# Last batch's second-half MLP accumulation moved from `acc` to one score PSUM bank per row tile

A Trainium2 kernel in raw Bass, reviewed for correctness before it was run.

## The reference

~~~python
import numpy as np
import jax
import jax.numpy as jnp
def _softmax(x, axis=-1):
    return jax.nn.softmax(x, axis=axis)
def _gelu(x):
    return jax.nn.gelu(x, approximate=True)
def _silu(x):
    return jax.nn.silu(x)
def _sigmoid(x):
    return jax.nn.sigmoid(x)
def _layernorm(x, axis=-1, eps=1e-05):
    m = jnp.mean(x, axis=axis, keepdims=True)
    v = jnp.var(x, axis=axis, keepdims=True)
    return (x - m) / jnp.sqrt(v + eps)
def _scatter_add(tgt, idx, src, axis=0):
    return tgt.at[idx].add(src)
def _segment_sum(src, seg, n):
    return jax.ops.segment_sum(src, seg, n)
kernel_name = 'mk_adaln_d1_jaxref_r4_e0b12a'
def setup_inputs(seed: int=0):
    np.random.seed(seed)
    _w = jnp.asarray
    def _L0_attn_setup():
        import jax, jax.numpy as jnp
        import numpy as np
        key = jax.random.key(seed)
        k1, k2, k3 = jax.random.split(key, 3)
        N, S, D = (8, 512, 256)
        x = jax.random.normal(k1, (N, S, D), dtype=jnp.float32)
        std = np.sqrt(2.0 / D).astype(np.float32)
        w_lhs = jax.random.normal(k2, (1, 1, D), dtype=jnp.float32) * std
        w_rhs = jax.random.normal(k3, (1, 1, D), dtype=jnp.float32) * std
        return {'x': x, 'w_lhs': w_lhs, 'w_rhs': w_rhs}
    _L0_attn_in = _L0_attn_setup()
    def _L0_ffn_setup():
        import jax, jax.numpy as jnp
        import numpy as np
        HIDDEN = 256
        INTER = 1024
        key = jax.random.key(seed)
        k1, k2, k3, k4, k5 = jax.random.split(key, 5)
        hidden_states = jax.random.normal(k1, (4, 512, HIDDEN), dtype=jnp.float32)
        W1 = jax.random.normal(k2, (HIDDEN, INTER), dtype=jnp.float32) * (1.0 / np.sqrt(HIDDEN))
        b1 = jax.random.normal(k3, (INTER,), dtype=jnp.float32) * 0.02
        W2 = jax.random.normal(k4, (INTER, HIDDEN), dtype=jnp.float32) * (1.0 / np.sqrt(INTER))
        b2 = jax.random.normal(k5, (HIDDEN,), dtype=jnp.float32) * 0.02
        return {'hidden_states': hidden_states, 'W1': W1, 'b1': b1, 'W2': W2, 'b2': b2}
    _L0_ffn_in = _L0_ffn_setup()
    _L0_c = _w((lambda *s: np.random.randn(*s).astype(np.float32) * 0.05)(8, 256))
    _L0_wmod = _w((lambda *s: np.random.randn(*s).astype(np.float32) * 0.05)(256, 6 * 256) * 256 ** (-0.5))
    _d = {'L0_attn_x': _L0_attn_in['x'], 'L0_attn_w_lhs': _L0_attn_in['w_lhs'], 'L0_attn_w_rhs': _L0_attn_in['w_rhs'], 'L0_ffn_W1': _L0_ffn_in['W1'], 'L0_ffn_b1': _L0_ffn_in['b1'], 'L0_ffn_W2': _L0_ffn_in['W2'], 'L0_ffn_b2': _L0_ffn_in['b2'], 'L0_c': _L0_c, 'L0_wmod': _L0_wmod}
    _x0 = _d['L0_attn_x']
    _d['L0_attn_x'] = jax.random.normal(jax.random.fold_in(jax.random.key(seed), 1), (8, 1024, 256), dtype=_x0.dtype)
    del _x0
    return _d
def reference(L0_attn_x, L0_attn_w_lhs, L0_attn_w_rhs, L0_ffn_W1, L0_ffn_b1, L0_ffn_W2, L0_ffn_b2, L0_c, L0_wmod):
    def _L0_attn_ref(x, w_lhs, w_rhs):
        import jax, jax.numpy as jnp
        import numpy as np
        lhs = x * w_lhs
        rhs = x * w_rhs
        scores = jnp.einsum('nsd,ntd->nst', lhs, rhs)
        attn = jax.nn.softmax(scores, axis=2)
        return jnp.einsum('nst,ntd->nsd', attn, x)
    def _L0_ffn_ref(hidden_states, W1, b1, W2, b2):
        import jax, jax.numpy as jnp
        import numpy as np
        HIDDEN = 256
        INTER = 1024
        h = jax.nn.relu(jnp.einsum('bsh,hi->bsi', hidden_states, W1) + b1)
        return jnp.einsum('bsi,ih->bsh', h, W2) + b2
    x = L0_attn_x
    mod = (_silu(L0_c) @ L0_wmod).reshape(L0_c.shape[0], 6, 1, -1)
    sa, ca, ga, sb, cb, gb = (mod[:, 0], mod[:, 1], mod[:, 2], mod[:, 3], mod[:, 4], mod[:, 5])
    ga = (2 * (ga >= 0) - 1) * jnp.maximum(jnp.abs(ga), 0.25)
    gb = (2 * (gb >= 0) - 1) * jnp.maximum(jnp.abs(gb), 0.25)
    h = _layernorm(x, axis=-1) * (1 + ca) + sa
    x = x + ga * _L0_attn_ref(h, L0_attn_w_lhs, L0_attn_w_rhs)
    h = _layernorm(x, axis=-1) * (1 + cb) + sb
    x = x + gb * _L0_ffn_ref(h, L0_ffn_W1, L0_ffn_b1, L0_ffn_W2, L0_ffn_b2)
    return x
_drawn_inputs = setup_inputs
def setup_inputs(seed=0):
    import zlib
    import numpy as np
    out = dict(_drawn_inputs(seed))
    spreads = {}
    factors = {'L0_attn_w_lhs': 8.0, 'L0_attn_w_rhs': 8.0, 'L0_ffn_b1': 8.0, 'L0_ffn_b2': 8.0}
    for name, (base, spread) in spreads.items():
        noise = np.random.default_rng([zlib.crc32(name.encode()), seed]).standard_normal(out[name].shape)
        drawn = base * np.exp(spread * noise) if base else spread * noise
        out[name] = jnp.asarray(drawn.astype(out[name].dtype))
    for name, factor in factors.items():
        out[name] = (out[name] * factor).astype(out[name].dtype)
    return out
~~~

## The kernel before

This version failed with a data race:

~~~text
PsumBankConflict: PSUM bank conflict (core 0): DVE READ(acc) and the earlier PE WRITE(acc) both use PSUM bank 6, partitions 0-31, and nothing orders them: the earlier instruction is PE instruction #4467 and engine DVE is only synchronized with PE instructions through #4461. Two engines may not access one 2048-byte PSUM bank within the same 32-partition quadrant at the same time, reads included and whether or not their bytes overlap (here partitions 0-127 on PE and 0-127 on DVE): the bank is one single-ported RAM per partition and the hardware does not arbitrate. On trn2 the NEFF runs to completion and NRT reports TRAINIUM_NC_ERROR_TYPE_PSUM_COLLISION (NRT_EXEC_COMPLETED_WITH_ERR, code 1004), a colliding read can return corrupted data and a colliding Activation or DVE write is mostly dropped; measured for every pairing of a PE write, an Activation read or write and a DVE read or write in one block, clean across quadrants and across banks. Order the two with a semaphore wait, or put them on different banks. (neuron-cc's scheduler fences such pairs, in a pass concourse does not run; Tile serializes the accesses to each PSUM bank.)
Prior Instruction I-3035 :  PE Matmult out=[dt.float32@acc_set+256:[[1024, 128], [1, 256]]] in=[dt.float32r@W2hi_set+1792:[[2048, 128], [1, 256]], dt.float32r@hid_lo_set+128:[[1536, 128], [1, 128]]] start_tensor_calc=False stop_tensor_calc=True tile_size=(128, 128) tile_position=(0, 0)  update:S[tile_done]++1
[cut]
~~~

Parts that the change does not touch are left out, as marked.

~~~python
from contextlib import ExitStack
import concourse.bass as bass
from concourse import mybir
F32 = mybir.dt.float32
F32R = mybir.dt.float32r
ALU = mybir.AluOpType
ACT = mybir.ActivationFunctionType
AX = mybir.AxisListType
P = 128
EPS = 1e-5
BEFORE_STEPS = {
    "pe": """
        MA.0+ T0.0+ MF.1+ MF.0+ T0.1+ SA.0+
    """,
    "act": """
        MA.0+ T0.0+ T0.1+
    """,
    "dve": """
        L1.0+ SI.0+ N0.0+ L1.1+ T0.0+ N0.1+ T0.1+
    """,
    "pool": """
        L1.0+ N0.0+ L1.1+ N0.1+
# ... lines 23 to 26 left out
FIRST_STEPS = {
# ... lines 28 to 46 left out
SECOND_STEPS = {
# ... lines 48 to 71 left out
STEPS = {
# ... lines 73 to 96 left out
LAST_STEPS = {
# ... lines 98 to 119 left out
AFTER_STEPS = {
# ... lines 121 to 165 left out
def block_kernel(nc, x, w_lhs, w_rhs, W1, b1, W2, b2, cT, wmod, out):
    NB, ROWS, D = x.shape
    FF = W1.shape[1]
    T = ROWS // P
    DK = D // P
    FT = FF // P
    HR = ROWS // 2
    HT = T // 2
    QP = 32
    Q = P // QP
    RING = 3
    VW = D + 2
    assert T == 8 and DK == 2 and FT == 8 and HR == 512 and NB >= 4
    NF = 2 * FT
    first_col = [P * j for j in range(T)]
    first_col[3], first_col[7] = 2 * P, 6 * P
    PH = phases(NB)
    x_rows = x.rearrange("b (h t p) d -> b h p t d", p=P, h=2)
    out_rows = out.rearrange("b (h t p) d -> b h p t d", p=P, h=2)
    mod_rows = nc.dram_tensor("mod_rows", [NB, 4, D], F32, kind="Internal").ap()
    score_blocks = nc.dram_tensor("score_blocks", [2, P, Q * 2 * P], F32, kind="Internal").ap()
    block_rows = nc.dram_tensor("block_rows", [P, D * HT], F32, kind="Internal").ap()
    with ExitStack() as ctx:
        sb = lambda name, shape, dt=F32: ctx.enter_context(nc.sbuf_tensor(name, shape, dt))
        psum = lambda name, shape: ctx.enter_context(nc.psum_tensor(name, shape, F32))
        sem = lambda name: ctx.enter_context(nc.semaphore(name))
# ... lines 192 to 197 left out
        mod_a, mod_b = sb("mod_a", [P, 2 * DK]), sb("mod_b", [P, 2 * DK])
        attn_mod, gb_b2, gb_all = sb("attn_mod", [P, 2, D]), sb("gb_b2", [P, D]), sb("gb_all", [P, D])
        S = sb("S", [P, T, ROWS])
        with nc.sbuf_tensor("W1_sb", [P, DK, FF], F32) as W1_sb, nc.sbuf_tensor("W2_sb", [P, FT, D], F32) as W2_sb:
            pass
        with nc.sbuf_tensor("stage", [P, 2, Q, HT, 2, QP], F32) as stage, nc.sbuf_tensor("between", [P, 2, T, P], F32), \
                nc.sbuf_tensor("lower", [P, 2, Q, HT, 2, QP], F32) as lower:
            pass
        Phi, Plo = sb("Phi", [P, RING, T, P], F32R), sb("Plo", [P, RING, T, P], F32R)
        with nc.sbuf_tensor("L_first", [P, DK, ROWS], F32) as L_first, nc.sbuf_tensor("R_first", [P, DK, ROWS], F32) as R_first:
# ... lines 208 to 210 left out
        with nc.sbuf_tensor("V_unsplit", [P, T, 2 * VW], F32) as V_unsplit:
            V_first = V_unsplit[:, :, VW:2 * VW]
        V = sb("V", [P, T, 2 * VW], F32R)
        x_cur = sb("x_cur", [P, T, D])
        x_mlp = sb("x_mlp", [P, T, D])
        ln_v, ln_t = sb("ln_v", [P, HT, D]), sb("ln_t", [P, HT, D])
        blocks = sb("blocks", [P, DK * Q * HT * QP])
        by_chunk = blocks[:].rearrange("p (q k t r) -> p k t q r", q=Q, t=HT, r=QP)
        by_feature = blocks[:].rearrange("p (i k t r) -> p k t i r", i=Q, t=HT, r=QP)
        featT = sb("featT", [P, DK, HR])
        hid = sb("hid", [P, 2, HR])
        hid_hi, hid_lo = sb("hid_hi", [P, RING, HR], F32R), sb("hid_lo", [P, RING, HR], F32R)
        h2hi, h2lo = sb("h2hi", [P, DK, ROWS], F32R), sb("h2lo", [P, DK, ROWS], F32R)
        stats, stats1 = sb("stats", [P, HT, 6]), sb("stats1", [P, HT, 6])
# ... lines 225 to 227 left out
        row_max, left_max = sb("row_max", [P, T]), sb("left_max", [P, HT])
        inv_sum = sb("inv_sum", [P, 1])
        mod_l, mod_r = sb("mod_l", [P, 2 * DK]), sb("mod_r", [P, 2 * DK])
        wmod_a = S[:, 7, :].rearrange("p (k n) -> p k n", k=DK)
        wmod_b = x_mlp[:].rearrange("p (k m) d -> p k (m d)", k=DK)
        cT_sb = hid[:, 0, 0:DK * NB].rearrange("p (k b) -> p k b", b=NB)
        siluT = hid[:, 0, 64:64 + DK * NB].rearrange("p (k b) -> p k b", b=NB)
        sig = hid[:, 1, 0:DK * NB].rearrange("p (k b) -> p k b", b=NB)
        sig1 = hid[:, 1, 64:64 + DK * NB].rearrange("p (k b) -> p k b", b=NB)
        sig2 = hid[:, 1, 128:128 + DK * NB].rearrange("p (k b) -> p k b", b=NB)
        signs = hid[:, 1, 256:256 + 2 * DK * NB].rearrange("p (m k b) -> p m k b", m=2, k=DK)
        mags = hid[:, 1, 320:320 + 2 * DK * NB].rearrange("p (m k b) -> p m k b", m=2, k=DK)
        row_cols = hid[:, 0, 256:256 + NB * 4 * DK]
        by_batch = hid[0:NB * 4 * DK, 0, 384:384 + P]
        score = [psum("score0", [P, ROWS]), psum("score1", [P, ROWS])]
        col = [psum("col0", [P, HR]), psum("col1", [P, HR])]
        acc = psum("acc", [P, 2, 2, D])
        mod_a_ps = score[1][:, 0:2 * DK * NB]
        mod_b_ps = acc[:, 0, 0, 0:4 * DK * NB]
        by_batch_ps = acc[0:NB * 4 * DK, 1, 0, 0:P]
        max_ps = score[1]
        featT_ps = [[col[0][:], col[1][:]], [score[1][:, 0:HR], score[1][:, HR:ROWS]]]
        first_max = [col[0], col[1]]
        first_turn = [score[1][:, 0:HR], score[1][:, HR:ROWS]]
        av_ps = [score[0][:, 0:VW], score[0][:, HR:HR + VW]]
        c_in, scale_in, bias_in = sem("c_in"), sem("scale_in"), sem("bias_in")
        wmod_a_in, wmod_b_in, w_in = sem("wmod_a_in"), sem("wmod_b_in"), sem("w_in")
        mods_stored = sem("mods_stored")
        ln1_in = sem("ln1_in")
        x_in = [sem("x_in0"), sem("x_in1")]
        attn_mod_in, gb_b2_in, gb_in = sem("attn_mod_in"), sem("gb_b2_in"), sem("gb_in")
        stored = [sem("stored0"), sem("stored1")]
        passed = sem("passed")
        const_ready, pool_const = sem("const_ready"), sem("pool_const")
        silu_step, sig_step = sem("silu_step"), sem("sig_step")
        modT_mm, mod_mm, mod_step = sem("modT_mm"), sem("mod_mm"), sem("mod_step")
        row_cols_ready = sem("row_cols_ready")
        modT_ready, mods_ready = sem("modT_ready"), sem("mods_ready")
        w_hi_ready, w_ready = sem("w_hi_ready"), sem("w_ready")
        scores_done, scores_read = sem("scores_done"), sem("scores_read")
        max_done, left_done, max_ready = sem("max_done"), sem("left_done"), sem("max_ready")
        stage_done, stage_stored, scores_turned = sem("stage_done"), sem("stage_stored"), sem("scores_turned")
        sub_done, exp_done, phi_done, plo_done = sem("sub_done"), sem("exp_done"), sem("phi_done"), sem("plo_done")
        sub_upper, exp_upper = sem("sub_upper"), sem("exp_upper")
        v_first = [sem("v_first0"), sem("v_first1")]
        featT_done, l_ready, r_ready = sem("featT_done"), sem("l_ready"), sem("r_ready")
        blocks_done, blocks_stored, turned, feat_mod = sem("blocks_done"), sem("blocks_stored"), sem("turned"), sem("feat_mod")
        mod_l_ready, mod_r_ready = sem("mod_l_ready"), sem("mod_r_ready")
        av_done, av_read, inv_ready = sem("av_done"), sem("av_read"), sem("inv_ready")
        av_scaled, x2_stats, x2_mv = sem("av_scaled"), sem("x2_stats"), sem("x2_mv")
        xc_done, xg_done = sem("xc_done"), sem("xg_done")
# ... lines 279 to 285 left out
        acc_first_done, acc_done, acc_mul, out_done = sem("acc_first_done"), sem("acc_done"), sem("acc_mul"), sem("out_done")
        last_lo_done, tile_done, tile_mul, tile_out = sem("last_lo_done"), sem("tile_done"), sem("tile_mul"), sem("tile_out")
        def wait(eng, semaphore, value):
            if not (isinstance(value, int) and value <= 0):
                eng.wait_ge(semaphore, value)
        def wait_apart(eng, semaphore, value):
            eng.wait_ge(semaphore, value)
            eng.sem_inc(passed, 1)
        def over_batches(eng, part):
# ... lines 295 to 299 left out
            part(NB - 1, PH["last"])
            part(NB, PH["after"])
        block = ctx.enter_context(nc.Block())
        @block.sync
        def _(sp):
# ... lines 305 to 330 left out
            def part(b, ph):
                f = b - 1
                for kind, n in ph.steps["sp"]:
                    if kind == "AM":
                        if ph is PH["second"]:
                            sp.wait_ge(av_read, T)
                        else:
                            wait(sp, xc_done, T // 2 * b)
                        sp.dma_start(attn_mod[:].rearrange("p a d -> p (a d)"),
                                     mod_rows[b, 0:2, :].rearrange("a d -> (a d)").partition_broadcast(P)).then_inc(attn_mod_in, 16)
                    elif kind == "GA":
                        sp.dma_start(gb_all[:], mod_rows[f, 2, :].partition_broadcast(P)).then_inc(gb_in, 16)
                    elif kind == "GB":
                        sp.dma_start(gb_b2[:], mod_rows[b, 3, :].partition_broadcast(P)).then_inc(gb_b2_in, 16)
# ... lines 345 to 366 left out
                    elif kind == "X0":
                        sp.wait_ge(xg_done, T // 2 * b + 2)
                        if ph is PH["first"]:
                            sp.wait_ge(ln2_done, 1)
                        sp.dma_start(x_cur[:, 0:HT, :], x_rows[b + 1, 0]).then_inc(x_in[0], 16)
# ... lines 372 to 377 left out
                    elif kind == "O1":
                        if ph is PH["after"]:
                            sp.wait_ge(tile_out, 2)
                        else:
# ... lines 382 to 388 left out
            part(NB - 1, PH["last"])
            part(NB, PH["after"])
            sp.wait_ge(stored[0], 16 * NB)
            sp.wait_ge(stored[1], 32 * NB + 32)
        @block.tensor
        def _(pe):
            def wmod_part(kk, m, start, width):
                staged, at = (wmod_a, m * D) if m < 2 else (wmod_b, (m - 2) * D)
                return staged[:, kk, at + start:at + start + width]
            def keep_busy(count):
                for _ in range(count):
                    nc.tensor.matmul(score[0][:, 0:P], ident[:], ident[:], start=True, stop=True)
            def modulation_by_feature(part, modT, spare):
                for k in range(DK):
                    for kk in range(DK):
                        last = nc.tensor.matmul(modT[:, k * NB:(k + 1) * NB], wmod_part(kk, part, k * P, P), siluT[:, kk, :],
                                                start=(kk == 0), stop=(kk == DK - 1))
                    keep_busy(spare)
                return last
            def part(b, ph):
                f = b - 1
                def second_layer(i):
                    slot, it = i % RING, i % FT
                    pe.wait_ge(hid_hi_done, NF * f + i + 1)
                    if i == 0:
                        pe.wait_ge(xg_done, T // 2 * f + T // 2)
                    elif it == 0:
                        pe.wait_ge(out_done, 4 * f + 2)
                    for tiles in [range(HT)] if it < FT - 1 else [range(0, 2), range(2, HT)]:
                        for t in tiles:
                            o, hi = acc[:, t // 2, t % 2, :], hid_hi[:, slot, t * P:(t + 1) * P]
                            nc.tensor.matmul(o, hi, W2hi[:, it, :], start=(it == 0 and t % 2 == 0), stop=False, skip_group_check=True)
                            nc.tensor.matmul(o, hi, W2lo[:, it, :], start=False, stop=False, skip_group_check=True)
                        if tiles[0] == 0:
                            pe.wait_ge(hid_lo_done, NF * f + i + 1)
                        for t in tiles:
                            o, lo = acc[:, t // 2, t % 2, :], hid_lo[:, slot, t * P:(t + 1) * P]
                            last = nc.tensor.matmul(o, lo, W2hi[:, it, :], start=False, stop=(it == FT - 1), skip_group_check=True)
                        if tiles[-1] == 1:
                            last.then_inc(acc_first_done, 1)
                    last.then_inc(acc_done, 1)
                for kind, n in ph.steps["pe"]:
                    if kind == "SC":
                        if ph is PH["first"] and n == 0:
                            pe.wait_ge(l_ready, 2 * DK)
                            pe.wait_ge(r_ready, 2 * DK)
                        elif n == 0:
                            pe.wait_ge(feat_done, DK * (ph.turn_base(b) - 1))
                            pe.wait_ge(av_read, T * b - 1)
                        elif ph is PH["first"] and n == 1:
                            pe.wait_ge(modT_ready, 2)
                        elif n == 1:
                            pe.wait_ge(sub_done, T * b)
                            if ph is PH["second"]:
                                pe.wait_ge(feat_mod, DK * ph.turn_base(b))
                        else:
                            pe.wait_ge(scores_read, T * b + n - 1)
                        at = first_col[n]
                        left = 0 if n < HT or ph is PH["first"] else HR
                        for lo_col in range(left, ROWS, HR):
                            start_col = max(at, lo_col)
                            width = lo_col + HR - start_col
                            if width <= 0:
                                continue
                            if ph is PH["first"] and n == 0 and lo_col == 0:
                                continue
                            if n == 0 and lo_col == HR:
                                wait(pe, av_read, T * b)
                            o = score[n % 2][:, start_col:lo_col + HR]
                            tile, cols = slice(n * P, (n + 1) * P), slice(start_col, lo_col + HR)
                            for kk in range(DK):
                                if ph is PH["first"]:
                                    last = nc.tensor.matmul(o, L_first[:, kk, tile], R_first[:, kk, cols], start=(kk == 0), stop=(kk == DK - 1))
                                    continue
                                nc.tensor.matmul(o, Lhi[:, kk, tile], Rhi[:, kk, cols], start=(kk == 0), stop=False)
                                nc.tensor.matmul(o, Lhi[:, kk, tile], Rlo[:, kk, cols], start=False, stop=False)
                                last = nc.tensor.matmul(o, Llo[:, kk, tile], Rhi[:, kk, cols], start=False, stop=(kk == DK - 1))
                        for i in range(left // P, at // P):
                            if i == at // P - 1:
                                pe.wait_ge(scores_read, T * b + i + 1)
                            last = nc.tensor.transpose(score[n % 2][:, i * P:(i + 1) * P], S[:, i, n * P:(n + 1) * P], ident[:])
                        last.then_inc(scores_done, 1)
                    elif kind == "F":
                        half, it = n // FT, n % FT
                        if it == 0:
                            pe.wait_ge(feat_done, DK * (ph.turn_base(b) + half))
                        pe.wait_ge(col_read, NF * f + n + 1)
                        tile, cols = slice(it * P, (it + 1) * P), slice(half * HR, (half + 1) * HR)
                        for kk in range(DK):
                            nc.tensor.matmul(col[n % 2][:], W1hi[:, kk, tile], h2hi[:, kk, cols], start=(kk == 0), stop=False)
                            nc.tensor.matmul(col[n % 2][:], W1hi[:, kk, tile], h2lo[:, kk, cols], start=False, stop=False)
                            last = nc.tensor.matmul(col[n % 2][:], W1lo[:, kk, tile], h2hi[:, kk, cols], start=False, stop=(kk == DK - 1))
                        last.then_inc(col_done, 1)
                    elif kind == "G":
                        second_layer(n)
                    elif kind == "GT":
                        pe.wait_ge(hid_lo_done, NF * f + NF - 1)
                        pe.wait_ge(hid_hi_done, NF * f + NF)
                        for t in range(HT):
                            o, cols = acc[:, t // 2, t % 2, :], slice(t * P, (t + 1) * P)
                            for i in (NF - 2, NF - 1):
                                slot, it = i % RING, i % FT
                                nc.tensor.matmul(o, hid_hi[:, slot, cols], W2hi[:, it, :], start=False, stop=False, skip_group_check=True)
                                nc.tensor.matmul(o, hid_hi[:, slot, cols], W2lo[:, it, :], start=False, stop=False, skip_group_check=True)
                                if i == NF - 1 and t == 0:
                                    pe.wait_ge(last_lo_done, 1)
                                last = nc.tensor.matmul(o, hid_lo[:, slot, cols], W2hi[:, it, :], start=False, stop=(it == FT - 1), skip_group_check=True)
                            last.then_inc(tile_done, 1)
                    elif kind == "MA":
                        pe.wait_ge(pool_const, 2)
                        keep_busy(20)
                        pe.wait_ge(silu_step, 1)
                        pe.wait_ge(wmod_a_in, 16)
                        for at, m in enumerate((1, 0)):
                            last = modulation_by_feature(m, mod_a_ps[:, at * DK * NB:(at + 1) * DK * NB], 1)
                        last.then_inc(modT_mm, 1)
                        keep_busy(2)
                    elif kind == "T0":
                        pe.wait_ge(v_first[n], HT)
                        if n == 1:
                            pe.wait_ge(modT_ready, 2)
                        for kk in range(DK):
                            for t in range(HT):
                                last = nc.tensor.transpose(featT_ps[n][kk][:, t * P:(t + 1) * P], V_first[:, n * HT + t, kk * P:(kk + 1) * P], ident[:])
                            last.then_inc(featT_done, 1)
                    elif kind == "SA":
                        pe.wait_ge(l_ready, DK)
                        pe.wait_ge(r_ready, DK)
                        for kk in range(DK):
                            nc.tensor.matmul(score[0][:, 0:HR], L_first[:, kk, 0:P], R_first[:, kk, 0:HR], start=(kk == 0), stop=(kk == DK - 1))
                    elif kind == "MF":
                        pe.wait_ge(wmod_b_in, 16)
                        last = modulation_by_feature((4, 3, 2, 5)[n], mod_b_ps[:, n * DK * NB:(n + 1) * DK * NB], 1 if ph is PH["before"] else 0)
                        if n == 3:
                            last.then_inc(modT_mm, 1)
                    elif kind == "MD":
                        pe.wait_ge(row_cols_ready, 1)
                        nc.tensor.transpose(by_batch_ps, row_cols, ident[:]).then_inc(mod_mm, 1)
                    elif kind == "WR":
                        pe.wait_ge(w_ready, 2)
                    elif kind == "MB":
                        pe.wait_ge(scores_read, T * b + HT * (n + 1))
                        if ph is not PH["first"] and n == 1:
                            pe.wait_ge(max_ready, b)
                        for j in range(n * HT, (n + 1) * HT):
                            o = max_ps[:, j * P:(j + 1) * P]
                            if ph is PH["first"]:
                                o = first_max[n][:, j % HT * P:(j % HT + 1) * P]
                            last = nc.tensor.transpose(o, row_max[:, j:j + 1].broadcast_to([P, P]), ident[:])
                        last.then_inc(max_done, 1)
                    elif kind == "TP":
# ... lines 540 to 550 left out
                    elif kind == "AV":
                        if n >= 2:
                            pe.wait_ge(av_read, T * b + n - 1)
                        slot, o = n % RING, av_ps[n % 2]
                        if ph is PH["first"]:
# ... lines 556 to 576 left out
        def _(act):
# ... lines 578 to 580 left out
            def part(b, ph):
                f = b - 1
                for kind, n in ph.steps["act"]:
                    if kind == "F":
                        act.wait_ge(col_done, NF * f + n + 1)
                        if n >= 2:
                            act.wait_ge(hid_lo_done, NF * f + n - 1)
                        nc.scalar.activation(hid[:, n % 2, :], col[n % 2][:], ACT.Relu, bias=b1T[:, n % FT:n % FT + 1]).then_inc(col_read, 1)
                        act.wait_ge(col_read, NF * f + n + 3)
                        if n >= RING:
                            act.wait_ge(acc_done, NF * f + n - RING + 1)
                        nc.scalar.activation(hid_hi[:, n % RING, :], hid[:, n % 2, :], ACT.Copy).then_inc(hid_hi_done, 1)
                    elif kind in ("TH", "T2"):
                        mod = mod_a if kind == "TH" else mod_b
# ... lines 595 to 600 left out
                        if not by_tensor:
                            act.wait_ge(turned, 16 * Q * (turn if ph is PH["first"] else turn - 1) + 16 * Q)
                        for kk in range(DK):
                            wait(act, feat_done, DK * turn + kk - 1)
# ... lines 605 to 618 left out
                    elif kind == "WS":
                        act.wait_ge(bias_in, 32)
                        act.wait_ge(w_in, 32)
                        nc.scalar.activation(W1hi[:], W1_sb[:], ACT.Copy).then_inc(w_hi_ready, 1)
                        nc.scalar.activation(W2hi[:], W2_sb[:], ACT.Copy).then_inc(w_hi_ready, 1)
                    elif kind == "L1" and n == 0:
                        nc.scalar.activation(mod_a[:], mod_cols[:, b + 1, 0:2 * DK], ACT.Copy).then_inc(mod_a_ready, 1)
# ... lines 626 to 648 left out
                    elif kind == "VN":
# ... lines 650 to 652 left out
                        for t in range(HT):
                            i = n * HT + t
                            nc.scalar.activation(ln_v[:, t, :], x_cur[:, i, :], ACT.Identity, bias=nm1[:, i:i + 1]).then_inc(v_mean, 1)
                    elif kind == "V":
                        act.wait_ge(v_ln, HT * (2 * b + n - 1))
                        act.wait_ge(av_done, T * b)
                        nc.scalar.activation(V[:, n * HT:(n + 1) * HT, VW:VW + D], ln_v[:], ACT.Copy).then_inc(v_hi, 1)
                    elif kind == "EX":
                        tile = S[:, HT if ph is PH["first"] and n < HT else 0:T, n * P:(n + 1) * P]
# ... lines 662 to 675 left out
        def _(dve):
            V_ = nc.vector
# ... lines 678 to 680 left out
            def silu():
# ... lines 682 to 685 left out
                dve.wait_ge(sig_step, 3)
                V_.tensor_tensor(siluT, cT_sb, sig2, ALU.mult).then_inc(silu_step, 1)
            def modulation_by_feature(first, modT):
                modT = modT.rearrange("p (n b) -> p b n", b=NB)
# ... lines 690 to 692 left out
            def gates():
                g = mod_b_ps[:, 2 * DK * NB:4 * DK * NB].rearrange("p (m k b) -> p m k b", m=2, k=DK)
                V_.tensor_scalar(signs, g, 0.0, 2.0, ALU.is_ge, ALU.mult).then_inc(mod_step, 1)
                V_.tensor_scalar(mags, g, -1.0, None, ALU.mult).then_inc(mod_step, 1)
                dve.wait_ge(mod_step, 2)
                V_.tensor_tensor(mags, mags, g, ALU.max).then_inc(mod_step, 1)
# ... lines 699 to 702 left out
                ga, gb = mags[:, 0, :, :], out[:, 2, :, :]
                V_.scalar_tensor_tensor(ga, signs[:, 0, :, :], -1.0, ga, ALU.add, ALU.mult).then_inc(mod_step, 1)
                V_.scalar_tensor_tensor(gb, signs[:, 1, :, :], -1.0, mags[:, 1, :, :], ALU.add, ALU.mult).then_inc(mod_step, 1)
                dve.wait_ge(mod_step, 6)
                mod = mod_cols[:].rearrange("p b (n k) -> p n k b", k=DK)
                V_.tensor_tensor(out[:, 0, :, :], mod[:, 0, :, :], ga, ALU.mult)
                V_.tensor_tensor(out[:, 1, :, :], mod[:, 1, :, :], ga, ALU.mult)
                V_.tensor_tensor(out[:, 3, :, :], gb, b2T[:].unsqueeze(2).broadcast_to([P, DK, NB]), ALU.mult).then_inc(row_cols_ready, 1)
            def part(b, ph):
                f = b - 1
                for kind, n in ph.steps["dve"]:
# ... lines 714 to 746 left out
                    elif kind == "ST":
                        dve.wait_ge(scores_read, T * b + n + 1)
                        V_.transpose(stage[:, n // 2, :, :, n % 2, :], S[:, n, HR:ROWS].rearrange("p (v u r) -> p u v r", v=HT, r=QP)).then_inc(stage_done, 1)
                    elif kind == "MX":
                        wait_apart(dve, scores_turned, 16 * Q * 2 * b)
# ... lines 752 to 762 left out
                    elif kind == "AV":
# ... lines 764 to 767 left out
                        if ph is PH["first"]:
                            if n == 0:
                                dve.wait_ge(attn_mod_in, 16)
                            V_.scalar_tensor_tensor(product, product, inv_sum[:], attn_mod[:, 0, :], ALU.mult, ALU.mult).then_inc(av_scaled, 1)
                            dve.wait_ge(av_scaled, e)
                        dve.wait_ge(xc_done, T // 2 * b + n // 2 + 1)
                        if ph is PH["first"]:
                            V_.tensor_tensor(x_cur[:, n, :], product, x_cur[:, n, :], ALU.add).then_inc(av_read, 1)
                        else:
                            V_.scalar_tensor_tensor(x_cur[:, n, :], product, inv_sum[:], x_cur[:, n, :], ALU.mult, ALU.add).then_inc(av_read, 1)
                        dve.wait_ge(av_read, e)
                        V_.bn_stats(stats[:, n % HT, :], x_cur[:, n, :]).then_inc(x2_stats, 1)
                        wait_apart(dve, x2_stats, e)
# ... lines 781 to 804 left out
                    elif kind == "N0":
                        dve.wait_ge(ln1_rstd, n + 1)
                        for i in range(n * HT, n * HT + 2):
                            V_.tensor_scalar(V_first[:, i, 0:D], x_cur[:, i, :], nm1[:, i:i + 1], rs1[:, i:i + 1], ALU.add, ALU.mult).then_inc(v_first[n], 1)
                    elif kind == "T0":
                        cols = slice(n * HR, (n + 1) * HR)
                        if n == 0:
                            dve.wait_ge(modT_ready, 2)
                            dve.wait_ge(scale_in, 32)
                            V_.tensor_tensor(mod_r[:].rearrange("p (n k) -> p n k", k=DK), mod_cols[:, 0, 0:2 * DK].rearrange("p (n k) -> p n k", k=DK),
                                             wr[:].unsqueeze(1).broadcast_to([P, 2, DK]), ALU.mult).then_inc(mod_r_ready, 1)
                            dve.wait_ge(mod_r_ready, 1)
                        for kk in (1, 0):
# ... lines 818 to 820 left out
                            V_.tensor_scalar(R_first[:, kk, cols], featT_ps[n][kk], mod_r[:, kk:kk + 1], mod_r[:, DK + kk:DK + kk + 1],
                                             ALU.mult, ALU.add).then_inc(r_ready, 1)
                    elif kind == "V":
                        tiles = slice(n * HT, (n + 1) * HT)
                        dve.wait_ge(v_hi, 2 * b + n - 1)
                        V_.tensor_tensor(V[:, tiles, 0:D], ln_v[:], V[:, tiles, VW:VW + D].bitcast(F32), ALU.subtract).then_inc(v_done, 1)
                    elif kind in ("BH", "B2"):
                        if kind == "BH":
# ... lines 829 to 831 left out
                            turn = ph.turn(b, "T2", n)
                            dve.wait_ge(ln2_done, 2 * (b if n == 0 else f) + n + 1)
                        wait(dve, feat_mod, DK * turn)
                        chunks = ln_t[:].rearrange("p t (k q r) -> p k t q r", k=DK, r=QP)
                        V_.transpose(by_chunk[:, 0], chunks[:, 0])
                        V_.transpose(by_chunk[:, 1], chunks[:, 1]).then_inc(blocks_done, 1)
                    elif kind in ("TH", "T2"):
                        turn, cols = ph.turn(b, kind, n), slice(n * HR, (n + 1) * HR)
                        for kk in range(DK):
                            dve.wait_ge(feat_hi, DK * turn + kk + 1)
                            if kind == "TH":
                                V_.scalar_tensor_tensor(Llo[:, kk, cols], featT[:, kk, :], wl[:, kk:kk + 1],
                                                        Lhi[:, kk, cols].bitcast(F32), ALU.mult, ALU.subtract)
                                V_.scalar_tensor_tensor(Rlo[:, kk, cols], featT[:, kk, :], wr[:, kk:kk + 1],
                                                        Rhi[:, kk, cols].bitcast(F32), ALU.mult, ALU.subtract).then_inc(feat_done, 1)
                            else:
                                V_.tensor_tensor(h2lo[:, kk, cols], featT[:, kk, :], h2hi[:, kk, cols].bitcast(F32),
                                                 ALU.subtract).then_inc(feat_done, 1)
                    elif kind == "F":
                        dve.wait_ge(hid_hi_done, NF * f + n + 1)
                        V_.tensor_tensor(hid_lo[:, n % RING, :], hid[:, n % 2, :], hid_hi[:, n % RING, :].bitcast(F32),
                                         ALU.subtract).then_inc(last_lo_done, 1)
                    elif kind == "OT":
                        for t in range(HT):
                            o = acc[:, t // 2, t % 2, :]
                            dve.wait_ge(tile_done, t + 1)
                            V_.tensor_tensor(ln_v[:, t, :], o, gb_all[:], ALU.mult).then_inc(tile_mul, 1)
                            dve.wait_ge(tile_mul, t + 1)
                            V_.tensor_tensor(x_mlp[:, HT + t, :], ln_v[:, t, :], x_mlp[:, HT + t, :], ALU.add).then_inc(tile_out, 1)
                    elif kind == "OUT":
                        if n == 0:
                            dve.wait_ge(gb_in, 16 * b)
                            dve.wait_ge(xg_done, T // 2 * b)
                        for a in range(2):
                            if a == 0:
                                dve.wait_ge(acc_first_done, 2 * f + n + 1)
                            else:
                                dve.wait_ge(acc_done, NF * f + FT * (n + 1))
                            V_.tensor_tensor(acc[:, a, :, :], acc[:, a, :, :], gb_all[:].unsqueeze(1).broadcast_to([P, 2, D]),
                                             ALU.mult).then_inc(acc_mul, 1)
                            tiles = slice(n * HT + 2 * a, n * HT + 2 * a + 2)
                            dve.wait_ge(acc_mul, 4 * f + 2 * n + a + 1)
                            V_.tensor_tensor(x_mlp[:, tiles, :], acc[:, a, :, :], x_mlp[:, tiles, :], ALU.add).then_inc(out_done, 1)
                    elif kind == "VL":
                        if n == 0:
                            dve.wait_ge(attn_mod_in, 16 * (b + 1))
                        for t in range(HT):
                            i = n * HT + t
                            dve.wait_ge(v_mean, HT * (2 * b + n - 2) + t + 1)
                            V_.scalar_tensor_tensor(ln_v[:, t, :], ln_v[:, t, :], rs1[:, i:i + 1], attn_mod[:, 0, :], ALU.mult, ALU.mult).then_inc(v_ln, 1)
                    elif kind == "VO":
                        for half in range(2):
# ... lines 884 to 894 left out
        def _(pool):
            G = nc.gpsimd
# ... lines 897 to 901 left out
            def statistics(mv, nm, rs, h, eps_done, rstd_done, count):
                tiles = slice(h * HT, (h + 1) * HT)
                G.tensor_scalar(nm[:, tiles], mv[:, tiles, 0], -1.0, 0.0, ALU.mult, ALU.add)
                G.tensor_scalar(var_eps[:], mv[:, tiles, 1], 1.0, EPS, ALU.mult, ALU.add).then_inc(eps_done, 1)
                pool.wait_ge(eps_done, count)
                G.tensor_tensor(rs[:, tiles], var_eps[:], half_power[:], ALU.pow).then_inc(rstd_done, 1)
# ... lines 908 to 913 left out
            def part(b, ph):
                f = b - 1
                for kind, n in ph.steps["pool"]:
# ... lines 917 to 928 left out
                    elif kind == "N0":
                        pool.wait_ge(ln1_rstd, n + 1)
                        for i in range(n * HT + 2, (n + 1) * HT):
                            G.tensor_scalar(V_first[:, i, 0:D], x_cur[:, i, :], nm1[:, i:i + 1], rs1[:, i:i + 1], ALU.add, ALU.mult).then_inc(v_first[n], 1)
                    elif kind == "WS":
                        for i, (lo, hi, both) in enumerate(((W1lo, W1hi, W1_sb[:]), (W2lo, W2hi, W2_sb[:]))):
# ... lines 935 to 962 left out
def kernel(L0_attn_x, L0_attn_w_lhs, L0_attn_w_rhs, L0_ffn_W1, L0_ffn_b1, L0_ffn_W2, L0_ffn_b2, L0_c, L0_wmod):
# ... lines 964 to 980 left out
    args = [nc.dram_tensor(name, a.shape, mybir.dt.from_np(a.dtype), kind="ExternalInput").ap() for name, a in arrays.items()]
    out = nc.dram_tensor("out", arrays["x"].shape, F32, kind="ExternalOutput").ap()
# ... lines 983 to 986 left out
~~~

## The change

In the closing phase no scores or attention products remain, so the four banks of `score0` and `score1` are free. The second half of the last batch's second MLP layer now accumulates there, one 128-row tile per bank through `last_acc`. The vector engine can then drain tile t while the tensor engine finishes tile t+1 in another bank. The accumulation also no longer has to wait until the first half has been read out of `acc`.

~~~diff
--- before.py
+++ after.py
@@ -248,8 +248,9 @@
         max_ps = score[1]
         featT_ps = [[col[0][:], col[1][:]], [score[1][:, 0:HR], score[1][:, HR:ROWS]]]
         first_max = [col[0], col[1]]
         first_turn = [score[1][:, 0:HR], score[1][:, HR:ROWS]]
+        last_acc = [score[t // 2][:, t % 2 * HR:t % 2 * HR + D] for t in range(HT)]
         av_ps = [score[0][:, 0:VW], score[0][:, HR:HR + VW]]
         c_in, scale_in, bias_in = sem("c_in"), sem("scale_in"), sem("bias_in")
         wmod_a_in, wmod_b_in, w_in = sem("wmod_a_in"), sem("wmod_b_in"), sem("w_in")
         mods_stored = sem("mods_stored")
@@ -409,21 +410,24 @@
                 f = b - 1
                 def second_layer(i):
                     slot, it = i % RING, i % FT
                     pe.wait_ge(hid_hi_done, NF * f + i + 1)
+                    apart = ph is PH["after"] and i >= FT
                     if i == 0:
                         pe.wait_ge(xg_done, T // 2 * f + T // 2)
+                    elif it == 0 and apart:
+                        pe.wait_ge(av_read, T * NB)
                     elif it == 0:
                         pe.wait_ge(out_done, 4 * f + 2)
                     for tiles in [range(HT)] if it < FT - 1 else [range(0, 2), range(2, HT)]:
                         for t in tiles:
-                            o, hi = acc[:, t // 2, t % 2, :], hid_hi[:, slot, t * P:(t + 1) * P]
-                            nc.tensor.matmul(o, hi, W2hi[:, it, :], start=(it == 0 and t % 2 == 0), stop=False, skip_group_check=True)
+                            o, hi = last_acc[t] if apart else acc[:, t // 2, t % 2, :], hid_hi[:, slot, t * P:(t + 1) * P]
+                            nc.tensor.matmul(o, hi, W2hi[:, it, :], start=(it == 0 and (apart or t % 2 == 0)), stop=False, skip_group_check=True)
                             nc.tensor.matmul(o, hi, W2lo[:, it, :], start=False, stop=False, skip_group_check=True)
                         if tiles[0] == 0:
                             pe.wait_ge(hid_lo_done, NF * f + i + 1)
                         for t in tiles:
-                            o, lo = acc[:, t // 2, t % 2, :], hid_lo[:, slot, t * P:(t + 1) * P]
+                            o, lo = last_acc[t] if apart else acc[:, t // 2, t % 2, :], hid_lo[:, slot, t * P:(t + 1) * P]
                             last = nc.tensor.matmul(o, lo, W2hi[:, it, :], start=False, stop=(it == FT - 1), skip_group_check=True)
                         if tiles[-1] == 1:
                             last.then_inc(acc_first_done, 1)
                     last.then_inc(acc_done, 1)
@@ -484,9 +488,9 @@
                     elif kind == "GT":
                         pe.wait_ge(hid_lo_done, NF * f + NF - 1)
                         pe.wait_ge(hid_hi_done, NF * f + NF)
                         for t in range(HT):
-                            o, cols = acc[:, t // 2, t % 2, :], slice(t * P, (t + 1) * P)
+                            o, cols = last_acc[t], slice(t * P, (t + 1) * P)
                             for i in (NF - 2, NF - 1):
                                 slot, it = i % RING, i % FT
                                 nc.tensor.matmul(o, hid_hi[:, slot, cols], W2hi[:, it, :], start=False, stop=False, skip_group_check=True)
                                 nc.tensor.matmul(o, hid_hi[:, slot, cols], W2lo[:, it, :], start=False, stop=False, skip_group_check=True)
@@ -852,11 +856,10 @@
                         V_.tensor_tensor(hid_lo[:, n % RING, :], hid[:, n % 2, :], hid_hi[:, n % RING, :].bitcast(F32),
                                          ALU.subtract).then_inc(last_lo_done, 1)
                     elif kind == "OT":
                         for t in range(HT):
-                            o = acc[:, t // 2, t % 2, :]
                             dve.wait_ge(tile_done, t + 1)
-                            V_.tensor_tensor(ln_v[:, t, :], o, gb_all[:], ALU.mult).then_inc(tile_mul, 1)
+                            V_.tensor_tensor(ln_v[:, t, :], last_acc[t], gb_all[:], ALU.mult).then_inc(tile_mul, 1)
                             dve.wait_ge(tile_mul, t + 1)
                             V_.tensor_tensor(x_mlp[:, HT + t, :], ln_v[:, t, :], x_mlp[:, HT + t, :], ALU.add).then_inc(tile_out, 1)
                     elif kind == "OUT":
                         if n == 0:
~~~

## The check

The check is the build for the chip, then a run in the instruction-level simulator with its race detector on. The run must end, and the outputs must be finite and agree with the reference within bounds. The ways it can end:

A. it passes
B. a data race: two accesses to the same memory (SBUF, PSUM or DRAM) that nothing orders, a PSUM bank conflict among them
C. a semaphore race: a wait that different increments can meet, or an increment or clear that is not ordered with a wait and can change what the wait sees
D. deadlock or hang: instructions wait on each other for ever, whether the build finds the cycle, the simulator stops, or the run times out
E. NaN or inf turns up in an output or on the way
F. wrong values: finite, but they differ from the reference by more than the check allows
G. a read of memory that was never written or still holds another tile's data, or an access out of bounds
H. the build refuses the kernel: no space, an operand or instruction that the hardware rules do not allow, or a check of the builder such as low-precision accumulation
I. the chip stops the program with an error

## The review, before the run

**Banks.** `score0` and `score1` hold 1024 fp32 each, `col0` and `col1` 512 each, and `acc` 1024. In order of allocation that is banks 0-1, 2-3, 4, 5 and 6-7, which agrees with "bank 6" for `acc` in the earlier error. `score[t // 2][:, t % 2 * HR:t % 2 * HR + D]` starts at column 0 or 512, so tiles 0 to 3 sit in banks 0, 1, 2 and 3.

In `OT`, the vector engine reads bank t after `tile_done >= t + 1`, while PE writes only bank t+1 and above. The reported conflict was between tiles 0 and 1 sharing bank 6, and that sharing is gone.

**Earlier readers of the score banks.** PE's first write there is `G.8`, behind `pe.wait_ge(av_read, T * NB)`.
- `av_read` is incremented once per AV tile, on the vector instruction that updates `x_cur`. The last phase (b = NB-1) therefore ends at exactly T·NB, 64 for NB = 8.
- That wait covers every earlier vector-engine read: `av_ps` in banks 0-1, and the reads of `max_ps` in banks 2-3 that must precede the exponentials and hence AV.
- Score evacuations are ordered by the `scores_read` waits in `MB`, already passed in PE program order.
- If a tensor-engine turn (`TP`, `first_turn` in `score[1]`) feeds the last features, `F.8` waits on `feat_done`, which follows that read. `G.8` needs the hidden tile made from `F.8`.

**The dropped wait.** In this phase `G.8` no longer waits on `out_done >= 4 * f + 2`. That wait protected `acc`, which now receives nothing after `G.7`. `OUT.0` waits for `acc_first_done` 2f+1 (first part of `G.7`) and `acc_done` NF·f+8, then works in banks 6-7 while PE works in 0-3. The hidden ring is still guarded by `acc_done` in the scalar engine's `F`, not by `out_done`.

**Counts.** `G.0` to `G.13` give 14 `acc_done` increments. ACT's `F.15` needs NF·f+13, which `G.12` supplies. `acc_first_done` rises only at `G.7` in this phase, and only `OUT.0` needs it. `GT` gives four `tile_done` increments for four waits. The new wait is on work from an earlier phase, so it adds no cycle.

**Accumulation bits.** At i = 8, `start=(it == 0 and (apart or t % 2 == 0))` is true for all four tiles. Each bank needs its own clear, as the Trainium skill's PSUM page says a first matmul clears the whole bank over the quadrants it writes. No two tiles share a bank, so no start erases another tile's bits. `G.9` to `G.13` and `GT` use `start=False` on the same `last_acc[t]`, and `GT` adds i = 14 and 15. Had the old condition been kept, tile 1 would have added onto attention leftovers.

**Coverage and parsing.** All three writers (hi, lo, `GT`) and the `OT` reader are switched together. `last_acc[t] if apart else acc[...], hid_hi[...]` parses as a pair with the conditional first.

**Operands.** Output is [128, 256] fp32 inside one bank. `OT` has a single PSUM input. Its `tile_mul` wait orders `ln_v` before the add. Products and summation order are unchanged.

**Least trusted.** Two things rest on code not shown.
- `keep_busy` writes `score[0][:, 0:P]` with `start=True`, which would destroy tile 0 if it ran between `G.8` and `GT`. The visible calls are in `MA` and `modulation_by_feature`, used by `MA` and `MF`, and `MF` passes 0 outside the opening phase.
- The end of `O1` and the final `stored[1]` total of `32 * NB + 32` lie beyond the point where the previous run stopped. The total fits four 16-count stores for the last batch and two for each other, but the lines that issue them are not visible.

Chances: A 86%, B 4%, C 1%, D 3%, E 0.5%, F 4%, G 0.5%, H 0.5%, I 0.5%.

Forecast: A.

## The result

The version passed the check.

## Why

The earlier run decides what had to change. Its error names a PE write to `acc_set+256`, with `hid_lo_set+128`, `W2hi_set+1792` and an update of `tile_done`.
- A column offset of 256 in `acc` is tile 1.
- 1792 = 7·256 gives `it` = 7.
- `hid_lo` offset 128 is slot 0, tile 1. Slot 0 with `it` = 7 is i = 15.

So the write is the last matmul of tile 1 in `GT`. Each tile there has six matmuls, and 4467 − 4461 = 6, so the vector engine was synchronized only through the end of tile 0. It was reading tile 0 with nothing to order that read after the writes of tile 1 in the same 2 KiB bank. The `tile_done` wait was right for the tile and too weak for the bank.

**One bank per tile.** `score[t // 2][:, t % 2 * HR:t % 2 * HR + D]` starts each tile on its own 512-column bank. After `dve.wait_ge(tile_done, t + 1)` the vector engine reads bank t, while PE still writes only tiles t+1 and above. A step of `D` instead of `HR` would have put tiles 0 and 1 in bank 0 again. The second start would also have cleared tile 0's bits, so its `hid_lo` matmul at i = 8 would overwrite the sum (not run).

**The start flag.** Four banks need four clears, and `start=(it == 0 and (apart or t % 2 == 0))` gives them at i = 8. Under the old condition tiles 1 and 3 would add wherever earlier matmuls or transposes had left bits set. Bank 1, for example, held an `av_ps` result on the same columns (not run).

**All four sites moved.** The hi and lo passes of `second_layer`, `GT` and `OT` now all name `last_acc[t]`. Leaving `GT` on `acc` would have split the sum over two places (not run).

**Reuse of the score banks.** `pe.wait_ge(av_read, T * NB)` asks for 64 increments at NB = 8. These come from the vector instructions that consume each attention tile, and the last phase supplies the final eight. The softmax reads of `max_ps`, in lines left out, should come before the attention product through its data.

**The dropped `out_done` wait.** It kept `G.8` from overwriting `acc` before `OUT.0` had read it. `G.8` no longer writes `acc`. `OUT.0` still waits for `acc_first_done` before it touches bank 6 and for `acc_done` before it touches bank 7.

**What the evidence does not settle.**
- Whether the `av_read` wait is needed. The second-half features depend on the attention output, so the hidden-tile wait may already imply it. No run without it is shown.
- Which part of the change was enough by itself.
- Whether the kernel became faster. No times are shown.
- The step lists and the closing store lines are left out. That no `keep_busy` matmul falls on `score[0]` between `G.8` and `GT`, and that the store counts add up, rests on the run ending with correct values.

## On a chip

The pass shows that, in the simulator's model of this run, no two engines touch one bank within the same 32-partition quadrant unordered; no chip run is shown. The Trainium skill's page "PSUM — Partial Sum Buffer" reports accesses to different banks as clean on trn2, and says `has_written` bits are inherited from earlier kernels, which the per-bank start in the code covers. Timing, and whether the overlap pays, rest on nothing shown.

## The review in hindsight

The forecast was right. The deciding step was placing tiles 0 to 3 in banks 0 to 3 and concluding that PE "writes only bank t+1 and above" while bank t is read. It was backed by the check that "No two tiles share a bank, so no start erases another tile's bits", which ties the new start condition to the new layout.

The review stated that "The reported conflict was between tiles 0 and 1 sharing bank 6" without counting it out. The tool message allowed the proof: offset 256 is tile 1, and the six-instruction gap to #4461 is one tile's work in `GT`. The conclusion was correct all the same.

Its remaining doubts were `keep_busy` on `score[0]` and the final store count. Both depended on lines left out above, and the passing run answered them.

## What to carry to other kernels

When one engine drains results while another still produces neighbours, count PSUM banks as well as tiles: a per-tile semaphore does not order two tiles that share a bank. When accumulators move to separate banks, recheck which matmul carries the start flag, since a start clears bits only in its own bank, and two groups open at once in one bank and quadrant cannot both clear. Move every writer and reader together. Before dropping a wait that guarded the old location, check whether anything else still relies on it, and check what orders the new location's last readers and writers before the first new write.
